# A change to a kernel

A Trainium2 kernel in raw Bass. Each change is traced through the code before it is run; then its result is given, and at the end why.

## The reference

~~~python
import numpy as np
import jax
import jax.numpy as jnp
def _softmax(x, axis=-1):
    return jax.nn.softmax(x, axis=axis)
def _gelu(x):
    return jax.nn.gelu(x, approximate=True)
def _silu(x):
    return jax.nn.silu(x)
def _sigmoid(x):
    return jax.nn.sigmoid(x)
def _layernorm(x, axis=-1, eps=1e-05):
    m = jnp.mean(x, axis=axis, keepdims=True)
    v = jnp.var(x, axis=axis, keepdims=True)
    return (x - m) / jnp.sqrt(v + eps)
def _scatter_add(tgt, idx, src, axis=0):
    return tgt.at[idx].add(src)
def _segment_sum(src, seg, n):
    return jax.ops.segment_sum(src, seg, n)
kernel_name = 'mk_gnn_preln_d1_gnn_r8_2806d4'
def setup_inputs(seed: int=0):
    np.random.seed(seed)
    _w = jnp.asarray
    def _rec_inputs():
        import jax
        import jax.numpy as jnp
        _gk = jax.random.key(seed)
        x = -0.000202 + 1 * jax.random.normal(jax.random.fold_in(_gk, 1), (12500, 64), jnp.float32)
        src = jax.random.randint(jax.random.fold_in(_gk, 2), (400000,), 0, 12500, jnp.int32)
        dst = jax.random.randint(jax.random.fold_in(_gk, 3), (400000,), 0, 12500, jnp.int32)
        _o = jnp.argsort(dst, stable=True)
        src = src[_o]
        dst = dst[_o]
        return (x, src, dst)
    x, src, dst = _rec_inputs()
    def _L0_gnn_setup():
        import jax, jax.numpy as jnp
        import numpy as np
        N_NODES = 12500
        N_EDGES = 200000
        IN_CH = 64
        OUT_CH = 64
        key = jax.random.key(seed)
        k1, k2, k3, k4 = jax.random.split(key, 4)
        x = jax.random.normal(k1, (N_NODES, IN_CH), dtype=jnp.float32)
        edge_index = jax.random.randint(k2, (2, N_EDGES), 0, N_NODES, dtype=jnp.int64)
        W1 = jax.random.normal(k3, (2 * IN_CH, OUT_CH), dtype=jnp.float32) * (1.0 / np.sqrt(2 * IN_CH))
        b1 = jnp.zeros((OUT_CH,), dtype=jnp.float32)
        W2 = jax.random.normal(k4, (OUT_CH, OUT_CH), dtype=jnp.float32) * (1.0 / np.sqrt(OUT_CH))
        b2 = jnp.zeros((OUT_CH,), dtype=jnp.float32)
        return {'x': x, 'edge_index': edge_index, 'W1': W1, 'b1': b1, 'W2': W2, 'b2': b2}
    _L0_gnn_all = _L0_gnn_setup()
    _L0_gnn_in = {k: v for k, v in _L0_gnn_all.items() if k in ('W1', 'b1', 'W2', 'b2')}
    del _L0_gnn_all
    return {'x': x, 'src': src, 'dst': dst, 'L0_gnn_W1': _L0_gnn_in['W1'], 'L0_gnn_b1': _L0_gnn_in['b1'], 'L0_gnn_W2': _L0_gnn_in['W2'], 'L0_gnn_b2': _L0_gnn_in['b2']}
def reference(x, src, dst, L0_gnn_W1, L0_gnn_b1, L0_gnn_W2, L0_gnn_b2):
    import jax
    import jax.numpy as jnp
    def _L0_gnn_ref(x, edge_index, W1, b1, W2, b2):
        import jax, jax.numpy as jnp
        import numpy as np
        N_NODES = 12500
        N_EDGES = 200000
        IN_CH = 64
        OUT_CH = 64
        src = edge_index[0]
        dst = edge_index[1]
        x_i = x[dst]
        x_j = x[src]
        feat = jnp.concatenate([x_i, x_j - x_i], axis=-1)
        h = jnp.maximum(feat @ W1 + b1, 0.0) @ W2 + b2
        out = jax.ops.segment_max(h, dst, num_segments=x.shape[0])
        return jnp.where(jnp.isneginf(out), 0.0, out)
    edge_index = jnp.stack([src, dst])
    h = jnp.maximum(_layernorm(x, axis=-1), 0.0)
    x = x + _L0_gnn_ref(h, edge_index, L0_gnn_W1, L0_gnn_b1, L0_gnn_W2, L0_gnn_b2)
    return x
_drawn_inputs = setup_inputs
def setup_inputs(seed=0):
    import zlib
    import numpy as np
    out = dict(_drawn_inputs(seed))
    spreads = {'L0_gnn_b1': (0.0, 0.1), 'L0_gnn_b2': (0.0, 0.1)}
    factors = {}
    for name, (base, spread) in spreads.items():
        noise = np.random.default_rng([zlib.crc32(name.encode()), seed]).standard_normal(out[name].shape)
        drawn = base * np.exp(spread * noise) if base else spread * noise
        out[name] = jnp.asarray(drawn.astype(out[name].dtype))
    for name, factor in factors.items():
        out[name] = (out[name] * factor).astype(out[name].dtype)
    return out
~~~

## The kernel

This version passes the check below. Parts that the changes do not touch are left out, as marked.

~~~python
from contextlib import ExitStack
import concourse.bass as bass
from concourse import mybir
F32 = mybir.dt.float32
BF16 = mybir.dt.bfloat16
FP16 = mybir.dt.float16
I32 = mybir.dt.int32
ALU = mybir.AluOpType
ACT = mybir.ActivationFunctionType
AX_X = mybir.AxisListType.X
FLT_MAX = 3.4028234663852886e38
EPS = 1e-5
P = 128
def edge_conv(nc, x, src, dst, W1, b1, W2, b2, out):
    N, C = x.shape
    E = src.shape[0]
    TILES = E // P
    CHUNK = 10
    RING = 21
    CHUNKS = TILES // CHUNK
    TAIL = TILES - CHUNKS * CHUNK
    assert E == P * TILES and 0 < TAIL <= 8 and TAIL % 2 == 1
    W = CHUNK * C
    GROUP = 8
    GROUPS = (CHUNK + GROUP - 1) // GROUP
    NP = 125
    NJ = N // NP
    SPARE = 96
    SPRAY = 112
    assert NP * NJ == N
    PIECES, PJ = 5, NJ // 5
    BLOCK = 160
    SAMPLES = E // BLOCK
    SCOLS = SAMPLES // NP
    SHALF = SCOLS // 2
    TO_WHOLE = 1.5 * (1 << 23)
    assert SCOLS * NP == SAMPLES
    BLK_RING = 28
    BATCH = 10
    SEARCHES = NJ + 1
    AE_RING = 2
    ZW = 2500
    ZEROS = TILES * C // ZW
    assert ZEROS * ZW == TILES * C
    ZQ = 4
    assert ZEROS % ZQ == 0
    assert E + P * NJ < 1 << 24
    OCTET = 8
    PAGES = -(-N // (OCTET * P))
    PARTS = 3
    QUARTER = 32
    assert N - (PAGES - 1) * OCTET * P <= OCTET * QUARTER and PARTS * QUARTER <= P
    KEYS_AHEAD, MATCH_AHEAD, PICK_AHEAD, CHOOSE_AHEAD = 5, 4, 3, 2
    FREE = 2
    PRESET_AT = 5
    PREFIX = 17
    FIRST_PICK = PICK_AHEAD
    def picks_in(c):
        return FIRST_PICK <= c < CHUNKS
    def pick_number(c):
        return c - FIRST_PICK
    def picks_below(c):
        return max(0, min(c, CHUNKS) - FIRST_PICK)
    HELP_EVERY, HELP_SEMS = 8, 8
    HELP_FROM = 24
    HELP_ROWS = P // HELP_EVERY
    assert HELP_FROM > RING and HELP_ROWS * HELP_EVERY == P and HELP_ROWS % 4 == 0
    def helped(c):
        return HELP_FROM <= c < CHUNKS and (c - HELP_FROM) % HELP_EVERY == 0
    def help_number(c):
        return (c - HELP_FROM) // HELP_EVERY
    def gathered_tiles(c):
        if c == CHUNKS:
            return TAIL
        return CHUNK - 1 - helped(c) if picks_in(c) else CHUNK
    def gathered_count(c):
        return 16 * sum(gathered_tiles(d) for d in range(c % RING, c + 1, RING))
    BATCHED = 13
    BATCHES = -(-(CHUNKS + 1) // BATCHED)
    SRC_RING = 3
    SPLIT_AHEAD, FLAGS_AHEAD = KEYS_AHEAD + 2, 4
    MARKS = 2 * BATCHED
    assert CHUNKS % BATCHED == 0
    PAGES_FIRST = PAGES // 2 + 1
    with ExitStack() as ctx:
        def sb(name, shape, dt=F32):
            return ctx.enter_context(nc.sbuf_tensor(name, shape, dt))
        def psum(name, shape, dt=F32):
            return ctx.enter_context(nc.psum_tensor(name, shape, dt))
        def sem(name):
            return ctx.enter_context(nc.semaphore(name))
        a_table = nc.dram_tensor("a_table", [N, C], F32).ap()
        b_table = nc.dram_tensor("b_table", [N, C], F32).ap()
        edge_rows = nc.dram_tensor("a_edges", [E + P * NJ, C], F32).ap()
        state_rows = nc.dram_tensor("states", [E + 1, C], F32).ap()
        a_edges, states = edge_rows[0:E, :], state_rows[0:E, :]
        rows = sb("rows", [P, RING, W])
        a_fill = sb("a_fill", [P, AE_RING, W])
# ... lines 99 to 104 left out
        shared = sb("shared", [P, PAGES * PARTS * OCTET * C // 2])
        xs = shared[:, 0:NJ * C].rearrange("p (j c) -> p j c", c=C)
        table = shared[:, :].bitcast(BF16).rearrange("p (g t w) -> p g t w", t=PARTS, w=OCTET * C)
        zero_rows = rows[:, PREFIX:RING, :].rearrange("p s w -> p (s w)")[:, 0:ZW]
        page = a_fill[:, :, :].rearrange("p s w -> p (s w)")[:, 0:2 * OCTET * C].rearrange(
            "p (s w) -> p s w", s=2)
        a_rows = sb("a_rows", [P, NJ, C])
# ... lines 112 to 153 left out
        carry = sb("carry", [C, P])
        carry_cap = sb("carry_cap", [C, P])
        head = sb("head", [P, C])
        row_idx = sb("row_idx", [1, 2, P], I32)
        head_new = sb("head_new", [P, C])
        first_dst = sb("first_dst", [P, 1], I32)
        page_i = sb("page_i", [P, PAGES], I32)
# ... lines 161 to 182 left out
        w2_loaded = sem("w2_loaded")
        samples_loaded = [sem(f"samples_loaded{h}") for h in range(2)]
        dst_loaded = sem("dst_loaded")
        zero_row_set = sem("zero_row_set")
        zeros_stored = [sem(f"zeros_stored{s}") for s in range(ZQ)]
        w2_cleared = sem("w2_cleared")
        pool_const = sem("pool_const")
        pool_step = sem("pool_step")
        pool_ranks = sem("pool_ranks")
        dve_step = sem("dve_step")
        fill_step = sem("fill_step")
# ... lines 194 to 210 left out
        b_stored = sem("b_stored")
        a_stored = sem("a_stored")
        scatter_ready = sem("scatter_ready")
        a_scattered = sem("a_scattered")
# ... lines 215 to 223 left out
        a_loaded = [sem(f"a_loaded{s}") for s in range(AE_RING)]
        carry_set = sem("carry_set")
        row_idx_loaded = [sem(f"row_idx_loaded{s}") for s in range(2)]
        rows_helped = [sem(f"rows_helped{s}") for s in range(HELP_SEMS)]
        keep_ready = sem("keep_ready")
        z_ready = sem("z_ready")
        z_turned = sem("z_turned")
# ... lines 231 to 247 left out
        page_part = sem("page_part")
# ... lines 249 to 263 left out
        src_lanes = src.rearrange("(p t) -> p t", p=P)
        dst_lanes = dst.rearrange("(p t) -> p t", p=P)
        dst_blocks = dst.rearrange("(b k) -> b k", k=BLOCK)
        a_lanes = a_edges.rearrange("(p t) c -> p (t c)", p=P)
        state_lanes = states.rearrange("(p t) c -> p (t c)", p=P)
        ROW_PARTS = ((0, SPRAY), (SPRAY, NP))
        def at(index, column):
            return bass.IndirectOffsetOnAxis(ap=index[:, column:column + 1], axis=0)
        def pairs(tiles):
            return [(k, min(2, tiles - k)) for k in range(0, tiles, 2)]
        def groups(tiles):
            return [(g, min(GROUP, tiles - g * GROUP)) for g in range((tiles + GROUP - 1) // GROUP)]
        block = ctx.enter_context(nc.Block())
        @block.sync
        def _(sp):
            for h in range(2):
                now = slice(h * SHALF * BLOCK, (h + 1) * SHALF * BLOCK)
                for a, b in ROW_PARTS:
                    sp.dma_start(dst_rows[a:b, now], dst.rearrange("(p k) -> p k", p=NP)[a:b, now]).then_inc(samples_loaded[h], 16)
            for q in range(PIECES):
                for a, b in ROW_PARTS:
                    sp.dma_start(xs[a:b, q * PJ:(q + 1) * PJ, :],
                                 x_nodes[a:b, q * PJ:(q + 1) * PJ, :]).then_inc(x_loaded[q], 16)
            def load_src(q):
                tiles = min(BATCHED * CHUNK, TILES - q * BATCHED * CHUNK)
                sp.dma_start(src_idx[:, q % SRC_RING, :, :].rearrange("p k t -> p (k t)")[:, 0:tiles],
                             src_lanes[:, q * BATCHED * CHUNK:q * BATCHED * CHUNK + tiles]
                             ).then_inc(src_loaded[q % SRC_RING], 16)
            for q in range(SRC_RING):
                load_src(q)
            sp.dma_start(dst_all[:, 1:], dst_lanes).then_inc(dst_loaded, 16)
            sp.wait_ge(zero_row_set, 1)
            for z in range(ZEROS):
                if z >= ZQ:
                    sp.wait_ge(zeros_stored[z % ZQ], 16 * (z // ZQ))
                sp.dma_start(a_lanes[:, z * ZW:(z + 1) * ZW], zero_rows).then_inc(zeros_stored[z % ZQ], 16)
            for s in range(ZQ):
                sp.wait_ge(zeros_stored[s], 16 * ZEROS // ZQ)
            sp.wait_ge(a_scattered, 16 * NJ)
            sp.wait_ge(page_part, PAGES * PARTS)
            row_regs = [sp.alloc_register(f"row{k}") for k in range(4)]
            def load_row_idx(d):
                t = d * CHUNK + CHUNK - 2
                n = help_number(d)
                sp.dma_start(row_idx[0:1, n % 2, :], src_lanes[:, t:t + 1].rearrange("p o -> o p"),
                             allow_slow_non_contiguous=True).then_inc(row_idx_loaded[n % 2], 16)
            def help_chunk(d, part):
                n = help_number(d)
                if part == 0:
                    sp.wait_ge(row_idx_loaded[n % 2], 16 * (n // 2 + 1))
                    sp.wait_ge(z_turned, (d - RING + 1) * GROUPS)
                for p in range(part * HELP_ROWS, (part + 1) * HELP_ROWS):
                    if p % 4 == 0:
                        sp.load(row_regs, row_idx[0:1, n % 2, p:p + 4])
                    node = sp.snap(row_regs[p % 4], min_val=0, max_val=N - 1)
                    sp.dma_start(rows[p:p + 1, d % RING, (CHUNK - 2) * C:(CHUNK - 1) * C],
                                 b_table[bass.ds(node, 1), :]).then_inc(rows_helped[n % HELP_SEMS], 16)
            sp.wait_ge(b_stored, 32 * PIECES)
            load_row_idx(HELP_FROM)
            for c in range(CHUNKS + 1):
                if c % BATCHED == 1 and SRC_RING <= c // BATCHED + 2 < BATCHES:
                    q = c // BATCHED + 2
                    over = (q - SRC_RING) * BATCHED + BATCHED - 1
                    sp.wait_ge(gathered[over % RING], gathered_count(over))
                    sp.wait_ge(keys_split, q - SRC_RING + 1)
                    load_src(q)
                tiles = CHUNK if c < CHUNKS else TAIL
                if c >= 1:
                    sp.wait_ge(fill_step, (c - 1) * CHUNK + 1)
                sp.dma_start(a_fill[:, c % AE_RING, 0:tiles * C],
                             a_lanes[:, c * W:c * W + tiles * C]).then_inc(a_loaded[c % AE_RING], 16)
                part = (c - HELP_FROM) % HELP_EVERY
                d = c + HELP_EVERY - part
                if c >= HELP_FROM - HELP_EVERY and helped(d):
                    help_chunk(d, part)
                    if part == HELP_EVERY - 1 and helped(d + HELP_EVERY):
                        load_row_idx(d + HELP_EVERY)
            sp.wait_ge(picked, picks_below(CHUNKS) + FREE)
            sp.wait_ge(head_stored, 16)
            for a, b in ROW_PARTS:
                sp.dma_start(xs[a:b, :, :], x_nodes[a:b, :, :]).then_inc(x_again, 16)
            for g in range(NJ // BATCH):
                sp.wait_ge(out_ready, g + 1)
                for a, b in ROW_PARTS:
                    sp.dma_start(out_nodes[a:b, g * BATCH:(g + 1) * BATCH, :],
                                 a_rows[a:b, g * BATCH:(g + 1) * BATCH, :]).then_inc(out_stored, 16)
            sp.wait_ge(out_stored, 32 * (NJ // BATCH))
        @block.gpsimd
        def _(pool):
            nc.gpsimd.iota(rank_i[:, :], pattern=[[1, P + 1]], base=0, channel_multiplier=0).then_inc(pool_ranks, 1)
            nc.gpsimd.iota(page_i[:, :], pattern=[[P, PAGES]], base=0, channel_multiplier=1).then_inc(pool_ranks, 1)
            nc.gpsimd.iota(nid_i[0:NP, :], pattern=[[1, SEARCHES]], base=0, channel_multiplier=NJ).then_inc(pool_const, 1)
            nc.gpsimd.memset(ones[:, :], 1.0).then_inc(pool_step, 1)
            nc.gpsimd.memset(ident[:, :], 0.0).then_inc(pool_step, 1)
            nc.gpsimd.iota(lane_i[:, 0:1], pattern=[[0, 1]], base=-1, channel_multiplier=TILES).then_inc(pool_const, 1)
            nc.gpsimd.iota(first_idx[:, :], pattern=[[1, NJ]], base=E, channel_multiplier=NJ).then_inc(spare_set, 1)
            nc.gpsimd.iota(spare_i[:, :], pattern=[[1, NJ]], base=E, channel_multiplier=NJ).then_inc(spare_set, 1)
# ... lines 361 to 373 left out
            def gather_chunk(c, done=None):
                q, j = divmod(c, BATCHED)
                if j == 0:
                    pool.wait_ge(src_loaded[q % SRC_RING], (q // SRC_RING + 1) * 16)
                for t in range(gathered_tiles(c)):
                    nc.gpsimd.indirect_dma_start(
                        out=rows[:, c % RING, t * C:(t + 1) * C], out_offset=None,
                        in_=b_table, in_offset=at(src_idx[:, q % SRC_RING, j, :], t)).then_inc(done or gathered[c % RING], 16)
            def search(a, b):
                for j in range(a, min(b, SEARCHES)):
                    if j >= BLK_RING:
                        pool.wait_ge(blk_used, j - BLK_RING + 1)
                    nc.gpsimd.indirect_dma_start(
                        out=blocks[:, j % BLK_RING, :], out_offset=None,
                        in_=dst_blocks, in_offset=at(blk_idx, j)).then_inc(blk_loaded[j % BLK_RING], 16)
            pool.wait_ge(blk_ready, 1)
            search(0, SEARCHES)
            pool.wait_ge(b_stored, 32 * PIECES)
            for c in range(PREFIX):
                gather_chunk(c)
            pool.wait_ge(scatter_ready, 1)
            for s in range(ZQ):
                pool.wait_ge(zeros_stored[s], 16 * ZEROS // ZQ)
            def scatter_a(a, b):
                for j in range(a, b):
                    nc.gpsimd.indirect_dma_start(
                        out=edge_rows, out_offset=at(first_idx, j), in_=a_rows[:, j, :], in_offset=None).then_inc(a_scattered, 16)
            scatter_a(0, BATCH)
            pool.wait_ge(lane_idx_ready, 1)
            pool.wait_ge(a_stored, 32)
            nc.gpsimd.indirect_dma_start(
                out=a_fill[:, AE_RING - 1, W - C:W], out_offset=None,
# ... lines 406 to 409 left out
            for c in range(RING, CHUNKS + 1):
                pool.wait_ge(z_turned, (c - RING + 1) * GROUPS)
                if c < CHUNKS:
                    gather_chunk(c)
# ... lines 414 to 429 left out
        def _(act):
# ... lines 431 to 433 left out
            def count_blocks(until):
                for j in range(counted[0], until):
                    act.wait_ge(blk_loaded[j % BLK_RING], 16 * (j // BLK_RING + 1))
                    if j >= 2:
                        act.wait_ge(blk_used, j - 1)
                    nc.scalar.activation(junk_act[0:NP, j % 2 * BLOCK:(j % 2 + 1) * BLOCK], blocks[0:NP, j % BLK_RING, :],
                                         ACT.Sign, scale=-1.0, bias=nid_half[0:NP, j:j + 1],
                                         accum_out=below[0:NP, j:j + 1]).then_inc(blk_used, 1)
                counted[0] = until
            def square(q):
                act.wait_ge(centred, q + 1)
                if q >= 1:
                    act.wait_ge(var_ready, q)
                nc.scalar.activation(squares[0:NP, :], xs[0:NP, q * PJ:(q + 1) * PJ, :].rearrange("p j c -> p (j c)"),
                                     ACT.Square).then_inc(squared, 1)
            def deviation(q):
                act.wait_ge(var_ready, q + 1)
                nc.scalar.activation(stat[0:NP, q, 3, :], stat[0:NP, q, 2, :], ACT.Sqrt, scale=1.0 / C,
                                     bias=eps[0:NP, :]).then_inc(sd_ready, 1)
# ... lines 453 to 476 left out
            def load_page(g):
                first_row = g * OCTET * P
                full = min(P, (N - first_row) // OCTET)
                part = b_table[first_row:first_row + full * OCTET, :].rearrange("(l e) c -> l (e c)", e=OCTET)
                rest = (N - first_row) % OCTET if full < P else 0
                for top in range(0, PARTS * QUARTER, QUARTER) if g == PAGES - 1 else (0,):
                    act.dma_start(page[top:top + full, g % 2, :], part).then_inc(page_loaded[g % 2], 16)
                    if rest:
                        act.dma_start(page[top + full:top + full + 1, g % 2, 0:rest * C],
                                      b_table[N - rest:N, :].rearrange("(o e) c -> o (e c)", o=1)
                                      ).then_inc(page_loaded[g % 2], 16)
# ... lines 488 to 502 left out
            def flags(q):
                tiles = min(BATCHED * CHUNK, TILES - q * BATCHED * CHUNK)
                now = same[:, q * BATCHED * CHUNK:q * BATCHED * CHUNK + tiles]
                nc.scalar.activation(keep[:, q % 2, 0, 0:tiles], now, ACT.Relu)
                nc.scalar.activation(keep[:, q % 2, 1, 0:tiles], now, ACT.Copy, scale=FLT_MAX).then_inc(keep_ready, 1)
            def spread_keys(c):
                n = pick_number(c)
                q, j = divmod(c, BATCHED)
                act.wait_ge(keys_split, q + 1)
                act.wait_ge(keys_turned, n - 1 + FREE)
                nc.scalar.activation(key_diag[:, n % 2, :], ident_h[:, :], ACT.Copy,
                                     scale=key_octet[:, q % 2, 0, j:j + 1]).then_inc(keys_spread, 1)
            def mask(c):
                n = pick_number(c)
                act.wait_ge(picked, n + 1 + FREE)
                act.wait_ge(octets_marked, c // BATCHED + 1)
                act.wait_ge(chosen, n + FREE)
                for o in range(OCTET):
                    last = nc.scalar.activation(masked[:, o, :], ps_g[:, n % 2, o * C:(o + 1) * C], ACT.Copy,
                                                scale=octet_is[:, c % MARKS, o:o + 1])
                last.then_inc(octet_masked, 1)
            def step(c, k, tiles=CHUNK):
                if (c + FLAGS_AHEAD) % BATCHED == 0 and c >= BATCHED - FLAGS_AHEAD:
                    flags((c + FLAGS_AHEAD) // BATCHED)
                if picks_in(c + KEYS_AHEAD):
                    spread_keys(c + KEYS_AHEAD)
                for g, n in groups(tiles):
                    act.wait_ge(z_turned, c * GROUPS + g + 1)
                    full = n // 2 * P
                    last = nc.scalar.activation(zt[:, g, 0:full], ps_t[:, g, 0:full], ACT.Relu)
                    if n % 2:
                        last = nc.scalar.activation(zt[0:C, g, full:full + P], ps_t[0:C, g, full:full + P], ACT.Relu)
                    last.then_inc(relu_done, 1)
                if picks_in(c + CHOOSE_AHEAD):
                    mask(c + CHOOSE_AHEAD)
                act.wait_ge(max_step, c * CHUNK + tiles + 1)
                act.dma_start(state_lanes[:, c * W:c * W + tiles * C], state[:, k % 2, 0:tiles * C]
                              ).then_inc(state_stored[k % 2], 16)
            for g in range(PAGES):
# ... lines 542 to 545 left out
                for t in range(PARTS):
                    if t >= 1:
                        act.wait_ge(page_left, 1 + g * (PARTS - 1) + t)
                    nc.scalar.activation(table[:, g, t, :], page[:, g % 2, :], ACT.Copy).then_inc(page_part, 1)
                if g + 2 < PAGES:
                    act.wait_ge(page_part, (g + 1) * PARTS)
                    load_page(g + 2)
            act.wait_ge(page_part, PAGES * PARTS)
            for t in range(1, PARTS):
                quarter = slice(t * QUARTER, (t + 1) * QUARTER)
# ... lines 556 to 575 left out
        def _(pe):
# ... lines 577 to 584 left out
            def turn_h(g):
                if 4 * g % PJ == 0:
                    pe.wait_ge(centred, 4 * g // PJ + 1)
                if g >= 2:
                    pe.wait_ge(ht_ready, g - 1)
                for a in range(2):
                    last = nc.tensor.transpose(ps_t[:, g % 2, a * NP:(a + 1) * NP],
                                               xs[0:NP, 4 * g + 2 * a:4 * g + 2 * a + 2, :].rearrange("p j c -> p (j c)"),
                                               ident[0:NP, 0:NP])
                last.then_inc(ht_ps, 1)
            def products(g):
                pe.wait_ge(ht_ready, g + 1)
                if g >= 2:
                    pe.wait_ge(a_ready, g - 1)
                    pe.wait_ge(b_ready, g - 1)
                for a in range(2):
                    last = nc.tensor.matmul(ps_m[0:NP, g % 2, a * 2 * P:(a + 1) * 2 * P], ht[:, g % 2, a * NP:(a + 1) * NP],
                                            w1_diag[:, :, :, :].rearrange("p h w n -> p (h w n)"), start=True, stop=True)
                last.then_inc(ab_ps, 1)
# ... lines 604 to 618 left out
            def turn_keys(c):
                n = pick_number(c)
                pe.wait_ge(keys_spread, n + 1 + FREE)
                pe.wait_ge(keys_matched, n - 1 + FREE)
                nc.tensor.matmul(ps_k[n % 2], ones_h[:, :], key_diag[:, n % 2, :], start=True, stop=True).then_inc(keys_turned, 1)
            def pick(c, pages):
                n = pick_number(c)
                half = n % 2
                if pages[0] == 0:
                    pe.wait_ge(keys_matched, n + 1 + FREE)
                    pe.wait_ge(octet_masked, n - 1 + FREE)
                for g in pages:
                    for t in range(PARTS if g < PAGES - 1 else 1):
                        last = nc.tensor.matmul(ps_g[:, half, :], key_is[:, half, g, :], table[:, g, t, :],
                                                start=(g, t) == (0, 0), stop=g == PAGES - 1)
                if pages[-1] == PAGES - 1:
                    last.then_inc(picked, 1)
            def step(c, k, tiles=CHUNK):
                for g, n in groups(tiles):
                    pe.wait_ge(z_ready, c * GROUPS + g + 1)
                    for a, m in pairs(n):
                        t = g * GROUP + a
                        last = nc.tensor.transpose(ps_t[0:m * C, g, a * C:a * C + P],
                                                   rows[:, k % RING, t * C:(t + m) * C], ident[:, :])
                    last.then_inc(z_turned, 1)
                if picks_in(c + PICK_AHEAD):
                    pick(c + PICK_AHEAD, range(PAGES_FIRST))
                for g, n in groups(tiles):
                    pe.wait_ge(relu_done, c * GROUPS + g + 1)
                    for a, m in pairs(n):
                        last = nc.tensor.matmul(ps_m[:, g, a * C:(a + m) * C], zt[0:m * C, g, a * C:a * C + P],
                                                w2_pair[0:m * C, 0:m * C], start=True, stop=True)
                    last.then_inc(messages, 1)
                if picks_in(c + KEYS_AHEAD):
                    turn_keys(c + KEYS_AHEAD)
                if picks_in(c + PICK_AHEAD):
                    pick(c + PICK_AHEAD, range(PAGES_FIRST, PAGES))
# ... lines 656 to 664 left out
            step(CHUNKS, CHUNKS, TAIL)
            pe.wait_ge(max_step, CHUNKS * CHUNK + TAIL + 1)
            nc.tensor.transpose(ps_s[0:C, P:2 * P], state[:, 0, (TAIL - 1) * C:TAIL * C], ident[:, :]).then_inc(last_turned, 1)
            pe.wait_ge(carry_ready, 1)
            nc.tensor.transpose(ps_s[:, 2 * P:2 * P + C], carry_cap[:, :], ident[0:C, 0:C]).then_inc(carry_turned, 1)
        @block.vector
        def _(dve):
            steps = [0]
            def link(instruction):
                steps[0] += 1
                instruction.then_inc(dve_step, 1)
                dve.wait_ge(dve_step, steps[0])
            nc.vector.memset(w2_diag[:, :, :], 0.0).then_inc(w2_cleared, 1)
            nc.vector.memset(zero_rows, 0.0).then_inc(zero_row_set, 1)
            nc.vector.memset(blk_idx[:, :], 0)
            nc.vector.memset(ones_b[:, :], 1.0)
            dve.wait_ge(pool_ranks, 2)
            link(nc.vector.tensor_copy(rank[:, :], rank_i[:, :]))
            def nodes(values, n):
                return values[0:NP, 0:n].rearrange("p (o n) -> p o n", o=1).to_broadcast((NP, SHALF, n))
            def samples(k, h, n):
                return smp[0:NP, k, h * SHALF:(h + 1) * SHALF].rearrange("p (m o) -> p m o", o=1).to_broadcast((NP, SHALF, n))
# ... lines 687 to 712 left out
            def piece(q):
                return xs[0:NP, q * PJ:(q + 1) * PJ, :]
            def spread(values):
                return values.rearrange("p (j o) -> p j o", o=1).to_broadcast((NP, PJ, C))
            def centre(q):
                dve.wait_ge(x_loaded[q], 32)
                s = stat[0:NP, q, :, :]
                link(nc.vector.tensor_reduce(s[:, 0, :], piece(q), AX_X, ALU.add))
                link(nc.vector.tensor_scalar(s[:, 1, :], s[:, 0, :], 1.0 / C, None, ALU.mult))
                nc.vector.tensor_tensor(piece(q), piece(q), spread(s[:, 1, :]), ALU.subtract).then_inc(centred, 1)
            def variance(q):
                dve.wait_ge(squared, q + 1)
                nc.vector.tensor_reduce(stat[0:NP, q, 2, :], squares[0:NP, :].rearrange("p (j c) -> p j c", c=C),
                                        AX_X, ALU.add).then_inc(var_ready, 1)
            for q in range(PIECES + 1):
                if q < PIECES:
# ... lines 729 to 735 left out
                                        ALU.subtract).then_inc(w1_ready, 1)
                nc.vector.tensor_copy(w1_diag[half, h, 1, :], w1_raw[half, 1, :]).then_inc(w1_ready, 1)
            nc.vector.memset(a_rows[SPARE:, :, :], 0.0)
            dve.wait_ge(sd_ready, PIECES)
            link(nc.vector.reciprocal(stat[0:NP, :, 4, :], stat[0:NP, :, 3, :]))
            def lanes():
                dve.wait_ge(dst_loaded, 32)
                nc.vector.tensor_copy(first_dst[:, :], dst_all[:, 1:2])
                nc.vector.tensor_scalar(lane[:, 0:1], dst_all[:, 1:2], 0.5, None, ALU.add).then_inc(lane_idx_ready, 1)
                link(nc.vector.tensor_tensor(same[:, 0:TILES], dst_all[:, 1:], dst_all[:, 0:TILES], ALU.is_equal))
                link(nc.vector.tensor_tensor(lane[:, 2:3], dst_all[:, 1:2], dst_all[:, TILES:TILES + 1], ALU.is_equal))
                link(nc.vector.tensor_tensor(lane[:, 3:4], lane[:, 2:3], same[:, 0:1], ALU.mult))
                dve.wait_ge(pool_const, 3)
                nc.vector.tensor_scalar(diag[:, 0, :], ident[:, :], same[:, 0:1], None, ALU.mult)
                nc.vector.tensor_scalar(diag[:, 1, :], ident[:, :], lane[:, 3:4], None, ALU.mult).then_inc(diag_ready, 1)
                dve.wait_ge(diag_ready, 1)
                nc.vector.tensor_scalar(same[:, 0:TILES], same[:, 0:TILES], 2.0, -1.0, ALU.mult, ALU.add).then_inc(same_ready, 1)
                dve.wait_ge(caps_ps, 1)
                link(nc.vector.tensor_scalar(caps[:, :, :].rearrange("p f q -> p (f q)"), ps_s[0:C, 0:2 * P],
                                             2.0, -1.0, ALU.mult, ALU.add))
                link(nc.vector.tensor_scalar(caps[:, :, :], caps[:, :, :], FLT_MAX, None, ALU.mult))
# ... lines 757 to 786 left out
            for g in range(PAGES):
                for t in range(PARTS - 1):
                    dve.wait_ge(page_part, g * PARTS + t + 1)
                    nc.vector.tensor_tensor(page[:, g % 2, :], page[:, g % 2, :], table[:, g, t, :],
                                            ALU.subtract).then_inc(page_left, 1)
# ... lines 792 to 795 left out
            def tiles_of(c):
                return CHUNK if c < CHUNKS else TAIL
            def flag(c, kind, t):
                q, j = divmod(c, BATCHED)
                return keep[:, q % 2, kind, j * CHUNK + t:j * CHUNK + t + 1]
            def fill_ready(c):
                dve.wait_ge(a_loaded[c % AE_RING], (c // AE_RING + 1) * 16)
                dve.wait_ge(keep_ready, c // BATCHED + 1)
            def fill(c, t):
                slot = c % AE_RING
                if t == 0:
                    before = a_fill[:, 1 - slot, W - C:W]
                else:
                    before = a_fill[:, slot, (t - 1) * C:t * C]
                if c * CHUNK + t > 0:
                    dve.wait_ge(fill_step, c * CHUNK + t)
                here = a_fill[:, slot, t * C:(t + 1) * C]
                nc.vector.scalar_tensor_tensor(here, before, flag(c, 0, t), here,
                                               ALU.mult, ALU.add).then_inc(fill_step, 1)
            def add(c):
                dve.wait_ge(fill_step, c * CHUNK + tiles_of(c))
                if c < CHUNKS:
                    dve.wait_ge(gathered[c % RING], gathered_count(c))
                    if helped(c):
                        n = help_number(c)
                        dve.wait_ge(rows_helped[n % HELP_SEMS], 16 * P * (n // HELP_SEMS + 1))
                    if picks_in(c):
                        dve.wait_ge(chosen, pick_number(c) + 1 + FREE)
                else:
                    dve.wait_ge(ends_gathered, 16 + 16 * TAIL)
                for g, n in groups(tiles_of(c)):
                    part = slice(g * GROUP * C, (g * GROUP + n) * C)
                    nc.vector.tensor_tensor(rows[:, c % RING, part], rows[:, c % RING, part],
                                            a_fill[:, c % AE_RING, part], ALU.add).then_inc(z_ready, 1)
            def maximum(c, t):
                half = c % 2
# ... lines 832 to 842 left out
            def split_keys(q):
                half = q % 2
                column = src_idx[:, q % SRC_RING, :, CHUNK - 1]
                dve.wait_ge(src_loaded[q % SRC_RING], (q // SRC_RING + 1) * 16)
                link(nc.vector.tensor_scalar(key_bits[:, 0, :], column, 3, None, ALU.logical_shift_right))
                link(nc.vector.tensor_scalar(key_bits[:, 1, :], column, OCTET - 1, None, ALU.bitwise_and))
                if q >= 2:
                    dve.wait_ge(keys_spread, picks_below((q - 1) * BATCHED) + FREE)
                nc.vector.tensor_copy(key_octet[:, half, :, :], key_bits[:, :, :]).then_inc(keys_split, 1)
                dve.wait_ge(keys_split, q + 1)
                if q >= 2:
                    dve.wait_ge(octet_masked, picks_below((q - 1) * BATCHED) + FREE)
                nc.vector.tensor_tensor(
                    octet_is[:, half * BATCHED:(half + 1) * BATCHED, :],
                    octets[:, :].rearrange("p (k o) -> p k o", k=1).to_broadcast((P, BATCHED, OCTET)),
                    key_octet[:, half, 1, :].rearrange("p (k o) -> p k o", o=1).to_broadcast((P, BATCHED, OCTET)),
                    ALU.is_equal).then_inc(octets_marked, 1)
            def match_keys(c):
                n = pick_number(c)
                half = n % 2
                dve.wait_ge(keys_turned, n + 1 + FREE)
                dve.wait_ge(picked, n - 1 + FREE)
                nc.vector.tensor_tensor(
                    key_is[:, half, :, :],
                    ps_k[half].rearrange("p (o e) -> p o e", o=1).to_broadcast((P, PAGES, P)),
                    page_keys[:, :].rearrange("p (g o) -> p g o", o=1).to_broadcast((P, PAGES, P)),
                    ALU.is_equal).then_inc(keys_matched, 1)
            def choose(c):
                dve.wait_ge(octet_masked, pick_number(c) + 1 + FREE)
                nc.vector.tensor_reduce(rows[:, c % RING, W - C:W], masked[:, :, :].rearrange("p o c -> p c o"),
                                        AX_X, ALU.add).then_inc(chosen, 1)
            split_keys(0)
            for c in range(MATCH_AHEAD):
                if picks_in(c):
                    match_keys(c)
            LEAD = 2
            def fill_all(c):
                fill_ready(c)
                for t in range(CHUNK):
                    fill(c, t)
            for s in range(ZQ):
                dve.wait_ge(zeros_stored[s], 16 * ZEROS // ZQ)
            nc.vector.memset(state[:, 1, W - C:W], -FLT_MAX).then_inc(carry_set, 1)
            dve.wait_ge(ends_gathered, 16)
            dve.wait_ge(carry_set, 1)
# ... lines 888 to 890 left out
            for c in range(CHUNKS):
                add(c + 1)
                if (c + SPLIT_AHEAD) % BATCHED == 0 and c + SPLIT_AHEAD < CHUNKS:
                    split_keys((c + SPLIT_AHEAD) // BATCHED)
                if picks_in(c + MATCH_AHEAD):
                    match_keys(c + MATCH_AHEAD)
                filled = tiles_of(c + 2) if c + 2 <= CHUNKS else 0
                if filled:
                    fill_ready(c + 2)
                if c >= 2:
                    dve.wait_ge(state_stored[c % 2], c // 2 * 16)
                for t in range(CHUNK + LEAD):
# ... lines 903 to 906 left out
                    if t >= LEAD:
                        maximum(c, t - LEAD)
            dve.wait_ge(state_stored[0], CHUNKS // 2 * 16)
            for t in range(TAIL):
                maximum(CHUNKS, t)
# ... lines 912 to 926 left out
_INS = ["x", "src", "dst", "L0_gnn_W1", "L0_gnn_b1", "L0_gnn_W2", "L0_gnn_b2"]
def kernel(**inputs):
# ... lines 929 to 934 left out
    for name in _INS:
        a = _np.ascontiguousarray(inputs[name])
        arrays[f"in_{name}_dram"] = a
        args.append(nc.dram_tensor(f"in_{name}_dram", a.shape, _mybir.dt.from_np(a.dtype), kind="ExternalInput").ap())
    shape = arrays["in_x_dram"].shape
    args.append(nc.dram_tensor("out_dram", shape, _mybir.dt.float32, kind="ExternalOutput").ap())
# ... lines 941 to 944 left out
~~~

## The check

Each version is built for the chip and then run in the instruction-level simulator with its race detector on. The run must end, and the outputs must be finite and agree with the reference within bounds. A version can fail by a data race, a semaphore race, a deadlock, NaN or inf, wrong values, a read of memory that it has not written, or a refusal by the build. The simulator fills memory that was never written with NaN and refuses most reads of bytes that still belong to an earlier tile.

## Change 1, to the kernel above

~~~diff
--- before.py
+++ after.py
@@ -5,6 +5,7 @@
 BF16 = mybir.dt.bfloat16
 FP16 = mybir.dt.float16
 I32 = mybir.dt.int32
+U8 = mybir.dt.uint8
 ALU = mybir.AluOpType
 ACT = mybir.ActivationFunctionType
 AX_X = mybir.AxisListType.X
@@ -39,11 +40,6 @@
     BATCH = 10
     SEARCHES = NJ + 1
     AE_RING = 2
-    ZW = 2500
-    ZEROS = TILES * C // ZW
-    assert ZEROS * ZW == TILES * C
-    ZQ = 4
-    assert ZEROS % ZQ == 0
     assert E + P * NJ < 1 << 24
     OCTET = 8
     PAGES = -(-N // (OCTET * P))
@@ -53,7 +49,7 @@
     KEYS_AHEAD, MATCH_AHEAD, PICK_AHEAD, CHOOSE_AHEAD = 5, 4, 3, 2
     FREE = 2
     PRESET_AT = 5
-    PREFIX = 17
+    PREFIX = 2
     FIRST_PICK = PICK_AHEAD
     def picks_in(c):
         return FIRST_PICK <= c < CHUNKS
@@ -61,14 +57,23 @@
         return c - FIRST_PICK
     def picks_below(c):
         return max(0, min(c, CHUNKS) - FIRST_PICK)
-    HELP_EVERY, HELP_SEMS = 8, 8
-    HELP_FROM = 24
-    HELP_ROWS = P // HELP_EVERY
-    assert HELP_FROM > RING and HELP_ROWS * HELP_EVERY == P and HELP_ROWS % 4 == 0
+    HELP_EVERY, HELP_SEMS = 3, 8
+    HELP_FROM, HELP_AHEAD = 24, 9
+    EARLY = 3
+    SP_ROWS, ACT_ROWS = 24, (20, 20, 16)
+    ROW_RING = 8
+    SHIFT_AHEAD = HELP_AHEAD + 5
+    ROW_BYTES = C * 4
+    assert HELP_FROM > RING and SP_ROWS * HELP_EVERY + sum(ACT_ROWS) == P
+    assert SP_ROWS % 4 == 0 and len(ACT_ROWS) == HELP_EVERY and ROW_BYTES == 1 << 8
+    def helped_late(c):
+        return HELP_FROM <= c < CHUNKS and (c - HELP_FROM) % HELP_EVERY == 0
     def helped(c):
-        return HELP_FROM <= c < CHUNKS and (c - HELP_FROM) % HELP_EVERY == 0
+        return RING - EARLY <= c < RING or helped_late(c)
     def help_number(c):
-        return (c - HELP_FROM) // HELP_EVERY
+        return c - (RING - EARLY) if c < RING else EARLY + (c - HELP_FROM) // HELP_EVERY
+    def helped_chunk(n):
+        return RING - EARLY + n if n < EARLY else HELP_FROM + (n - EARLY) * HELP_EVERY
     def gathered_tiles(c):
         if c == CHUNKS:
             return TAIL
@@ -105,7 +110,6 @@
         shared = sb("shared", [P, PAGES * PARTS * OCTET * C // 2])
         xs = shared[:, 0:NJ * C].rearrange("p (j c) -> p j c", c=C)
         table = shared[:, :].bitcast(BF16).rearrange("p (g t w) -> p g t w", t=PARTS, w=OCTET * C)
-        zero_rows = rows[:, PREFIX:RING, :].rearrange("p s w -> p (s w)")[:, 0:ZW]
         page = a_fill[:, :, :].rearrange("p s w -> p (s w)")[:, 0:2 * OCTET * C].rearrange(
             "p (s w) -> p s w", s=2)
         a_rows = sb("a_rows", [P, NJ, C])
@@ -154,7 +158,7 @@
         carry = sb("carry", [C, P])
         carry_cap = sb("carry_cap", [C, P])
         head = sb("head", [P, C])
-        row_idx = sb("row_idx", [1, 2, P], I32)
+        row_at = sb("row_at", [1, ROW_RING, P], I32)
         head_new = sb("head_new", [P, C])
         first_dst = sb("first_dst", [P, 1], I32)
         page_i = sb("page_i", [P, PAGES], I32)
@@ -183,8 +187,6 @@
         w2_loaded = sem("w2_loaded")
         samples_loaded = [sem(f"samples_loaded{h}") for h in range(2)]
         dst_loaded = sem("dst_loaded")
-        zero_row_set = sem("zero_row_set")
-        zeros_stored = [sem(f"zeros_stored{s}") for s in range(ZQ)]
         w2_cleared = sem("w2_cleared")
         pool_const = sem("pool_const")
         pool_step = sem("pool_step")
@@ -224,6 +226,7 @@
         a_loaded = [sem(f"a_loaded{s}") for s in range(AE_RING)]
         carry_set = sem("carry_set")
         row_idx_loaded = [sem(f"row_idx_loaded{s}") for s in range(2)]
+        row_shifted = sem("row_shifted")
         rows_helped = [sem(f"rows_helped{s}") for s in range(HELP_SEMS)]
         keep_ready = sem("keep_ready")
         z_ready = sem("z_ready")
@@ -265,6 +268,7 @@
         dst_lanes = dst.rearrange("(p t) -> p t", p=P)
         dst_blocks = dst.rearrange("(b k) -> b k", k=BLOCK)
         a_lanes = a_edges.rearrange("(p t) c -> p (t c)", p=P)
+        b_bytes = b_table.bitcast(U8).rearrange("(o n) c -> o (n c)", o=1)
         state_lanes = states.rearrange("(p t) c -> p (t c)", p=P)
         ROW_PARTS = ((0, SPRAY), (SPRAY, NP))
         def at(index, column):
@@ -273,6 +277,10 @@
             return [(k, min(2, tiles - k)) for k in range(0, tiles, 2)]
         def groups(tiles):
             return [(g, min(GROUP, tiles - g * GROUP)) for g in range((tiles + GROUP - 1) // GROUP)]
+        def fetch_row(eng, reg, p, d):
+            at_byte = bass.RuntimeValue.of_register_unchecked(reg, min_val=0, max_val=(N - 1) * ROW_BYTES)
+            return eng.dma_start(rows[p:p + 1, d % RING, (CHUNK - 2) * C:(CHUNK - 1) * C].bitcast(U8),
+                                 b_bytes[:, bass.ds(at_byte, ROW_BYTES)])
         block = ctx.enter_context(nc.Block())
         @block.sync
         def _(sp):
@@ -292,34 +300,28 @@
             for q in range(SRC_RING):
                 load_src(q)
             sp.dma_start(dst_all[:, 1:], dst_lanes).then_inc(dst_loaded, 16)
-            sp.wait_ge(zero_row_set, 1)
-            for z in range(ZEROS):
-                if z >= ZQ:
-                    sp.wait_ge(zeros_stored[z % ZQ], 16 * (z // ZQ))
-                sp.dma_start(a_lanes[:, z * ZW:(z + 1) * ZW], zero_rows).then_inc(zeros_stored[z % ZQ], 16)
-            for s in range(ZQ):
-                sp.wait_ge(zeros_stored[s], 16 * ZEROS // ZQ)
-            sp.wait_ge(a_scattered, 16 * NJ)
-            sp.wait_ge(page_part, PAGES * PARTS)
-            row_regs = [sp.alloc_register(f"row{k}") for k in range(4)]
             def load_row_idx(d):
                 t = d * CHUNK + CHUNK - 2
                 n = help_number(d)
-                sp.dma_start(row_idx[0:1, n % 2, :], src_lanes[:, t:t + 1].rearrange("p o -> o p"),
+                sp.dma_start(row_at[0:1, n % ROW_RING, :], src_lanes[:, t:t + 1].rearrange("p o -> o p"),
                              allow_slow_non_contiguous=True).then_inc(row_idx_loaded[n % 2], 16)
-            def help_chunk(d, part):
+            for n in range(EARLY + 2):
+                load_row_idx(helped_chunk(n))
+            row_regs = [sp.alloc_register(f"row{k}") for k in range(SP_ROWS)]
+            def help_rows(d, top, count):
                 n = help_number(d)
-                if part == 0:
-                    sp.wait_ge(row_idx_loaded[n % 2], 16 * (n // 2 + 1))
+                sp.wait_ge(row_shifted, n + 1)
+                if d >= RING:
                     sp.wait_ge(z_turned, (d - RING + 1) * GROUPS)
-                for p in range(part * HELP_ROWS, (part + 1) * HELP_ROWS):
-                    if p % 4 == 0:
-                        sp.load(row_regs, row_idx[0:1, n % 2, p:p + 4])
-                    node = sp.snap(row_regs[p % 4], min_val=0, max_val=N - 1)
-                    sp.dma_start(rows[p:p + 1, d % RING, (CHUNK - 2) * C:(CHUNK - 1) * C],
-                                 b_table[bass.ds(node, 1), :]).then_inc(rows_helped[n % HELP_SEMS], 16)
+                sp.load(row_regs[0:count], row_at[0:1, n % ROW_RING, top:top + count])
+                for p in range(top, top + count):
+                    fetch_row(sp, row_regs[p - top], p, d).then_inc(rows_helped[n % HELP_SEMS], 16)
             sp.wait_ge(b_stored, 32 * PIECES)
-            load_row_idx(HELP_FROM)
+            for n in range(EARLY):
+                for top in range(0, P, 16):
+                    help_rows(helped_chunk(n), top, 16)
+            sp.wait_ge(a_scattered, 16 * NJ)
+            sp.wait_ge(page_part, PAGES * PARTS)
             for c in range(CHUNKS + 1):
                 if c % BATCHED == 1 and SRC_RING <= c // BATCHED + 2 < BATCHES:
                     q = c // BATCHED + 2
@@ -333,11 +335,12 @@
                 sp.dma_start(a_fill[:, c % AE_RING, 0:tiles * C],
                              a_lanes[:, c * W:c * W + tiles * C]).then_inc(a_loaded[c % AE_RING], 16)
                 part = (c - HELP_FROM) % HELP_EVERY
-                d = c + HELP_EVERY - part
-                if c >= HELP_FROM - HELP_EVERY and helped(d):
-                    help_chunk(d, part)
-                    if part == HELP_EVERY - 1 and helped(d + HELP_EVERY):
-                        load_row_idx(d + HELP_EVERY)
+                d = c + HELP_AHEAD - part
+                if helped_late(d) and d >= HELP_FROM:
+                    ahead = helped_chunk(help_number(d) + 2)
+                    if part == 0 and helped(ahead):
+                        load_row_idx(ahead)
+                    help_rows(d, part * SP_ROWS, SP_ROWS)
             sp.wait_ge(picked, picks_below(CHUNKS) + FREE)
             sp.wait_ge(head_stored, 16)
             for a, b in ROW_PARTS:
@@ -392,8 +395,6 @@
             for c in range(PREFIX):
                 gather_chunk(c)
             pool.wait_ge(scatter_ready, 1)
-            for s in range(ZQ):
-                pool.wait_ge(zeros_stored[s], 16 * ZEROS // ZQ)
             def scatter_a(a, b):
                 for j in range(a, b):
                     nc.gpsimd.indirect_dma_start(
@@ -521,6 +522,14 @@
                     last = nc.scalar.activation(masked[:, o, :], ps_g[:, n % 2, o * C:(o + 1) * C], ACT.Copy,
                                                 scale=octet_is[:, c % MARKS, o:o + 1])
                 last.then_inc(octet_masked, 1)
+            act_regs = [act.alloc_register(f"act_row{k}") for k in range(max(ACT_ROWS))]
+            def help_rows(d, part):
+                n = help_number(d)
+                top, count = SP_ROWS * HELP_EVERY + sum(ACT_ROWS[:part]), ACT_ROWS[part]
+                act.wait_ge(row_shifted, n + 1)
+                act.load(act_regs[0:count], row_at[0:1, n % ROW_RING, top:top + count])
+                for p in range(top, top + count):
+                    fetch_row(act, act_regs[p - top], p, d).then_inc(rows_helped[n % HELP_SEMS], 16)
             def step(c, k, tiles=CHUNK):
                 if (c + FLAGS_AHEAD) % BATCHED == 0 and c >= BATCHED - FLAGS_AHEAD:
                     flags((c + FLAGS_AHEAD) // BATCHED)
@@ -535,6 +544,9 @@
                     last.then_inc(relu_done, 1)
                 if picks_in(c + CHOOSE_AHEAD):
                     mask(c + CHOOSE_AHEAD)
+                part = (c - HELP_FROM) % HELP_EVERY
+                if helped_late(c + HELP_AHEAD - part):
+                    help_rows(c + HELP_AHEAD - part, part)
                 act.wait_ge(max_step, c * CHUNK + tiles + 1)
                 act.dma_start(state_lanes[:, c * W:c * W + tiles * C], state[:, k % 2, 0:tiles * C]
                               ).then_inc(state_stored[k % 2], 16)
@@ -675,7 +687,6 @@
                 instruction.then_inc(dve_step, 1)
                 dve.wait_ge(dve_step, steps[0])
             nc.vector.memset(w2_diag[:, :, :], 0.0).then_inc(w2_cleared, 1)
-            nc.vector.memset(zero_rows, 0.0).then_inc(zero_row_set, 1)
             nc.vector.memset(blk_idx[:, :], 0)
             nc.vector.memset(ones_b[:, :], 1.0)
             dve.wait_ge(pool_ranks, 2)
@@ -736,6 +747,12 @@
                                         ALU.subtract).then_inc(w1_ready, 1)
                 nc.vector.tensor_copy(w1_diag[half, h, 1, :], w1_raw[half, 1, :]).then_inc(w1_ready, 1)
             nc.vector.memset(a_rows[SPARE:, :, :], 0.0)
+            def shift_rows(n, count=1):
+                for m in range(max(n, n + count - 2), n + count):
+                    dve.wait_ge(row_idx_loaded[m % 2], 16 * (m // 2 + 1))
+                here = row_at[0:1, n % ROW_RING:n % ROW_RING + count, :]
+                nc.vector.tensor_scalar(here, here, 8, None, ALU.logical_shift_left).then_inc(row_shifted, count)
+            shift_rows(0, EARLY + 2)
             dve.wait_ge(sd_ready, PIECES)
             link(nc.vector.reciprocal(stat[0:NP, :, 4, :], stat[0:NP, :, 3, :]))
             def lanes():
@@ -810,8 +827,8 @@
                 if c * CHUNK + t > 0:
                     dve.wait_ge(fill_step, c * CHUNK + t)
                 here = a_fill[:, slot, t * C:(t + 1) * C]
-                nc.vector.scalar_tensor_tensor(here, before, flag(c, 0, t), here,
-                                               ALU.mult, ALU.add).then_inc(fill_step, 1)
+                nc.vector.copy_predicated(here, flag(c, 0, t).bitcast(I32).to_broadcast((P, C)),
+                                          before).then_inc(fill_step, 1)
             def add(c):
                 dve.wait_ge(fill_step, c * CHUNK + tiles_of(c))
                 if c < CHUNKS:
@@ -880,8 +897,6 @@
                 fill_ready(c)
                 for t in range(CHUNK):
                     fill(c, t)
-            for s in range(ZQ):
-                dve.wait_ge(zeros_stored[s], 16 * ZEROS // ZQ)
             nc.vector.memset(state[:, 1, W - C:W], -FLT_MAX).then_inc(carry_set, 1)
             dve.wait_ge(ends_gathered, 16)
             dve.wait_ge(carry_set, 1)
@@ -894,6 +909,8 @@
                     split_keys((c + SPLIT_AHEAD) // BATCHED)
                 if picks_in(c + MATCH_AHEAD):
                     match_keys(c + MATCH_AHEAD)
+                if helped_late(c + SHIFT_AHEAD) and help_number(c + SHIFT_AHEAD) >= EARLY + 2:
+                    shift_rows(help_number(c + SHIFT_AHEAD))
                 filled = tiles_of(c + 2) if c + 2 <= CHUNKS else 0
                 if filled:
                     fill_ready(c + 2)
~~~

### Trace

1. The diff in order.
   - It adds `U8`, drops `ZW`/`ZEROS`/`ZQ`, and sets `PREFIX` to 2.
   - The help schedule becomes every 3 chunks, plus early chunks 18, 19, 20. Rows are split 24×3 on SP and 20+20+16 on ACT.
   - `zero_rows` and its semaphores go. `row_idx` [1,2,128] becomes `row_at` [1,8,128], with `row_shifted`.
   - `b_bytes` and `fetch_row` address `b_table` by byte, using unchecked registers.
   - SP loses the zero stores, loads five index rows early, fetches early rows and reorders its loop. Pool loses the zero waits.
   - ACT gains `help_rows`. DVE loses the zero memset and waits and gains `shift_rows`.
   - `fill` becomes `copy_predicated`.

2. Removed zeros: does any unwritten row of `a_edges` survive into `add`? Formerly a row was `before*flag + here`, so `here` had to be zero where the flag was 1. Now `here` is replaced wherever the flag is nonzero. Where an edge has the same dst as its predecessor, the possibly NaN row is overwritten. Where it differs, it is the first edge of its node, which the scatter over `first_idx` writes. The old sum already needed exactly that split: a scattered row with flag 1 would have been doubled. NaN * 0 is not formed, since there is no arithmetic. `add(c)` waits `fill_step` at `c*CHUNK + tiles_of(c)`, so it sees replaced rows only.

3. Lane starts: at c=0, t=0, `before` is `a_fill[:, 1, W-C:W]`, filled by the Pool gather, and DVE waits `ends_gathered` 16 first. `page` covers flat columns 0..1023 of `a_fill`; the gathered piece is 1216..1279. Disjoint. At c=1, t=0 `before` is slot 0 column 9, finished by `fill_step` 10. The tail fills 5 tiles from a load of 5 tiles.

4. Mask: `keep[...,0]` is Relu of ±1, so 1.0 or 0.0; the bits are 0x3f800000 or 0. The bitcast to I32 is [P,1] broadcast to [P,C]. The declaration of `keep` is not printed; a 4-byte type is what the bitcast needs, and `scale=FLT_MAX` written there would not survive in fp16. All inputs start at partition 0, so the differing-quadrant hang in the Trainium skill's page on VectorE does not arise.

5. Waits that left with the zeros: Pool's wait ordered zeros before the scatter, and there is no zero writer now. SP still waits `a_scattered` 16*NJ before reading `a_lanes`. DVE's wait protected `rows` slots 17..20 from reuse, and no zero source lives there now. No printed wait names `zeros_stored` or `zero_row_set` any more. The gathers for chunks from `PREFIX` up to `RING` lie in left-out Pool lines, so only their use of `PREFIX` can be presumed.

6. Early chunks: n=0,1,2 map to 18,19,20. `gathered_tiles(18)` = 10-1-1 = 8, so Pool writes tiles 0..7, SP tile 8 and `choose` tile 9. `gathered_count(18)`=128, and for 39, also helped, 256. SP waits `b_stored` before fetching. Eight calls of 16 rows make 128 rows.

7. Index loads: n=0..4 give `row_idx_loaded[0]` 48 and `[1]` 32. `shift_rows(0,5)` loops m=3,4 and waits 32 and 48, both full totals, so no partial count can satisfy them. The shift is in place over `row_at[0:1,0:5,:]`, and 12499<<8 = 3199744 stays exact in raw-bit mode. It increments `row_shifted` by 5. The general notes of the Trainium skill list compute semaphores as incremented by 1; whether a larger step is refused is not said. Readers wait n+1, which 5 satisfies only after all five rows are shifted.

8. First late trip: SP c=15 has part 0, d=24, n=3, ahead n=5, chunk 30. It loads slot 5, then waits `row_shifted` 4. DVE shifts n=5 at c=16 (16+14=30), waiting `[1]` ≥ 48. SP at c=15 needs `fill_step` 141, produced in DVE iteration 12, so there is no cycle. n=7 is loaded at SP c=21, needing a fill from DVE iteration 18, after iteration 16 passed its wait. Middle: d=150 is helped at c=141..143 and shifted at DVE iteration 136. Last: d=309 at c=300..302, n=98.

9. Does ring reuse in `row_at` race? n=8 (chunk 39) loads slot 0 at SP c=24; n=0 was read by SP, not by ACT. n=11 (chunk 48) loads slot 3 at c=33; ACT read n=3 in steps 15..17. SP c=33 has waited for a fill in DVE iteration 30, which waited `state_stored` for chunk 28, issued after ACT step 28's earlier loads. The chain is complete.

10. ACT has no explicit slot wait: is `rows[d%RING]` free? At c=15, d=24, slot 3, the previous user is chunk 3. ACT has waited `z_turned` for both groups of chunk 15, so the transposes of chunk 3 are complete. `b_table` is ready by the same chain, through Pool's `b_stored` wait. SP waits `z_turned` 8, chunk 3 complete. ACT rows 72..127 and SP rows 0..71 are disjoint and sum to 128.

11. `rows_helped[n%8]`: n=3 and n=11 share one. Chunk 48's fetch on SP needs chunk 27 turned, so `add(24)` has already passed its 2048 wait; on ACT step 39 even later. n=8 (chunk 39) against n=0 (chunk 18) needs chunk 18 turned, which follows `add(18)`. The largest wait is 2048*13 = 26624, reached exactly.

12. Registers: `of_register_unchecked` skips `snap`, and registers are rewritten by each `load`. Can an address go stale? A value built on a register goes stale if a derived result is cached. Here the offset is in bytes of a U8 view with unit stride, so no multiplication is needed, which leaves the register itself as offset. The maximum is 12498... corrected: (N-1)*256 = 3199744, plus 256 equals the end of the table. How the builder lowers it is not visible. Each DMA is issued on the same sequencer before its register is reloaded.

13. Weighing. No printed order is missing, no count is unmet, and all cycles close. The remaining risks are the DMA that carries unwritten `a_edges` rows into SBUF, the step of 5 on `row_shifted` and the unchecked register. The riskiest new access is the NaN row in `a_fill`, closed by `copy_predicated` under the same-dst flag before `add`'s `fill_step` wait. The forecast is a pass; failing that, a complaint about the unwritten rows would be the likeliest failure.

Verdict before the run: it passes the check (chance of passing: 74 in 100).

### Result

The version produced NaN or inf.

~~~text
NonfiniteError: a_edges has 79680 nan elements, 97.265625%
~~~

## Trying a fix

The message counts 79680 NaN elements as 97.265625% of a read of `a_edges`. That read has 81920 elements, or 128 lanes * 10 tiles * 64: one whole-chunk load of `a_lanes` into `a_fill`. Only 35 of its 1280 rows are finite, near the 40 expected with 12500 nodes over 400000 edges, since the scatter writes only each node's first edge and the spare rows. Removing the `zero_rows` stores left the other rows unwritten. `copy_predicated` would discard them, but the load reads them first. A repair can write them before the scatter, if it orders their source before its reuse. Restoring the stores with their Pool and DVE waits does this and keeps the new `fill`. The source stays at slot 17, and the stores finish before SP's early fetches into slots 18 to 20. `ZQ` becomes 2, as `row_shifted` also takes a semaphore.

~~~diff
--- before.py
+++ after.py
@@ -41,4 +41,10 @@
     SEARCHES = NJ + 1
     AE_RING = 2
+    ZERO_SLOT = 17
+    ZW = 2500
+    ZEROS = TILES * C // ZW
+    assert ZEROS * ZW == TILES * C
+    ZQ = 2
+    assert ZEROS % ZQ == 0
     assert E + P * NJ < 1 << 24
     OCTET = 8
@@ -111,4 +117,5 @@
         xs = shared[:, 0:NJ * C].rearrange("p (j c) -> p j c", c=C)
         table = shared[:, :].bitcast(BF16).rearrange("p (g t w) -> p g t w", t=PARTS, w=OCTET * C)
+        zero_rows = rows[:, ZERO_SLOT:RING, :].rearrange("p s w -> p (s w)")[:, 0:ZW]
         page = a_fill[:, :, :].rearrange("p s w -> p (s w)")[:, 0:2 * OCTET * C].rearrange(
             "p (s w) -> p s w", s=2)
@@ -188,4 +195,6 @@
         samples_loaded = [sem(f"samples_loaded{h}") for h in range(2)]
         dst_loaded = sem("dst_loaded")
+        zero_row_set = sem("zero_row_set")
+        zeros_stored = [sem(f"zeros_stored{s}") for s in range(ZQ)]
         w2_cleared = sem("w2_cleared")
         pool_const = sem("pool_const")
@@ -308,4 +317,11 @@
             for n in range(EARLY + 2):
                 load_row_idx(helped_chunk(n))
+            sp.wait_ge(zero_row_set, 1)
+            for z in range(ZEROS):
+                if z >= ZQ:
+                    sp.wait_ge(zeros_stored[z % ZQ], 16 * (z // ZQ))
+                sp.dma_start(a_lanes[:, z * ZW:(z + 1) * ZW], zero_rows).then_inc(zeros_stored[z % ZQ], 16)
+            for s in range(ZQ):
+                sp.wait_ge(zeros_stored[s], 16 * ZEROS // ZQ)
             row_regs = [sp.alloc_register(f"row{k}") for k in range(SP_ROWS)]
             def help_rows(d, top, count):
@@ -396,4 +412,6 @@
                 gather_chunk(c)
             pool.wait_ge(scatter_ready, 1)
+            for s in range(ZQ):
+                pool.wait_ge(zeros_stored[s], 16 * ZEROS // ZQ)
             def scatter_a(a, b):
                 for j in range(a, b):
@@ -688,4 +706,5 @@
                 dve.wait_ge(dve_step, steps[0])
             nc.vector.memset(w2_diag[:, :, :], 0.0).then_inc(w2_cleared, 1)
+            nc.vector.memset(zero_rows, 0.0).then_inc(zero_row_set, 1)
             nc.vector.memset(blk_idx[:, :], 0)
             nc.vector.memset(ones_b[:, :], 1.0)
@@ -898,4 +917,6 @@
                 for t in range(CHUNK):
                     fill(c, t)
+            for s in range(ZQ):
+                dve.wait_ge(zeros_stored[s], 16 * ZEROS // ZQ)
             nc.vector.memset(state[:, 1, W - C:W], -FLT_MAX).then_inc(carry_set, 1)
             dve.wait_ge(ends_gathered, 16)
~~~

Eighty stores of 2500 columns cover all 200000 columns of each lane, and both the scatter and the chunk loads wait for them. The SP stores depend only on an early DVE memset, so they add no cycle. Each of two semaphores counts 40 stores to 640; with `zero_row_set` and `row_shifted` that is one semaphore fewer than the passing kernel used. The main risk is a fault in the late help, shift or predicated-copy paths that the NaN stop hid. Chance of passing: 80 in 100.

The patched version passed the check.

The run confirms that rows written before the load clear the message, and that the late help, the shifts and `copy_predicated` pass with them; the patched version was not run on a chip. The patch removes the read of unwritten rows that the check refuses. By the code the outputs are the same with or without the zeros, since `copy_predicated` replaces those rows, so the patch quiets the check rather than mending a result. It gives up the removal of the zero stores: the scatter waits for them again, and the new early fetches come after them on SP. The gathers into slots 17 to 20 lie in left-out Pool lines; every Pool line after the restored waits comes behind the stores. `ZQ` = 2 allows two stores in flight where the first kernel allowed four. No hunk was tested alone.

## Why change 1 failed

The deciding rule is in the text of the check: the simulator fills memory never written with NaN, and a version fails by a read of memory that it has not written. Before the change, the stores of `zero_rows` and the `zeros_stored` waits gave every row of `a_edges` a value before the scatter and the loads.

By the code, only the checker objects: the chip would load stale bytes, and `copy_predicated` would replace each such row before `add` (not run).

The trace in hindsight. Step 2 asked whether an unwritten row survives into `add` and closed with "NaN * 0 is not formed, since there is no arithmetic". That answers for the final values only. It never tested the DMA that carries the rows into `a_fill`, though the load takes every row of a chunk and `scatter_a` writes at most one row per node there. Those two facts gave a certain failure at the first chunk.

Step 5 noted that no zero writer remained, yet looked only at ordering. Step 13 did name "the DMA that carries unwritten `a_edges` rows into SBUF", but ranked it below a pass, and called the same bytes closed by `copy_predicated`.

Its other two worries, the step of 5 on `row_shifted` and the unchecked register, stand unchanged in the patched version, which passed. The recounted numbers of steps 6 to 11 hold.

To carry over. When a change removes the initialising stores of a DRAM buffer and relies on a later select to discard the unwritten rows, check every DMA that loads them: under this check the load itself fails, whatever the select would do.
